# A change to a kernel

A Trainium2 kernel in raw Bass. Each change is traced through the code before it is run; then its result is given, and at the end why.

## The inputs

The reference program's inputs, by name, type and shape:

~~~text
x: float32 [4, 1024, 1024]
ctx_1024: float32 [4, 1024, 512]
L0_attn_w_qkv: float32 [1024, 3072]
L0_attn_w_out: float32 [1024, 1024]
L0_xattn_Wq: float32 [128, 512]
L0_xattn_bq: float32 [128]
L0_xattn_Wk: float32 [128, 512]
L0_xattn_bk: float32 [128]
L0_ffn_select_weight: float32 [8, 1024, 8]
L0_ffn_select_mean_diff: float32 [8, 1024]
L0_ffn_imp_center: float32 [8]
L0_ffn_imp_slope: float32 [8]
L0_ffn_lora_update: float32 [8, 1024, 8]
L0_ffn_lora_degen: float32 [8, 1024, 8]
L0_ffn_bias_w: float32 [8, 1024]
L0_ffn_debias_w: float32 [8, 1024]
~~~

## The kernel

This version passes the check below. Parts that the changes do not touch are left out, as marked.

~~~python
from contextlib import ExitStack
import concourse.bass as bass
from concourse import mybir
F32 = mybir.dt.float32
F32R = mybir.dt.float32r
BF16 = mybir.dt.bfloat16
F16 = mybir.dt.float16
I32 = mybir.dt.int32
ALU = mybir.AluOpType
ACT = mybir.ActivationFunctionType
AX_X = mybir.AxisListType.X
P = 128
BATCH, SEQ, DM = 4, 1024, 1024
HEADS, HD = 16, 64
PAIRS = HEADS // 2
TB = SEQ // P
KC = DM // P
CTX, CD = 512, 128
CC = CTX // P
CQ = SEQ // 4
EXPERTS, SEL, LOW = 8, 8, 8
FW = EXPERTS * SEL + EXPERTS * LOW + EXPERTS
GK = EXPERTS * LOW + EXPERTS
HALF = 512
EPS = 1e-5
PARTS = 4
# ... lines 27 to 35 left out
DVE_BODY = """
    X0 L70- L71- CL21 R0 X1 L00 L01 X2 R1 WL2+ L10 R2 X3 CL00+ L11 R3 OL1- X4 L20 L21 L30 L31 R4 CL01+
    X5 L40 L41 R5 WL0++ CL10+ L50 X6 OL0 L51 R6 CL11+ L60 L61 X7 WL1++ R7 CL20+
"""
ACT_BODY = """
    E00 E01 CH21 E10 E11 E20 E21 CH00+ E30 E31 OH1- E40 E41 CH01+ E50 E51 CH10+ OH0 E60 E61 CH11+ E70 E71
    CH20+
"""
POOL_BODY = """
# ... lines 45 to 84 stand in the diff
    SC3 P200+ P201+ P202+ P203+ P210+ P211+ P212+ P213+ S0+ S1+
"""
DVE_START = """
    AB0+ AB1+ CS SR00 SR01 AL0+ AB2+ SR02 AL1+ AB3+ SR03 AL2+ AB4+ SR04 AL3+ AB5+ SR05 AL4+ AB6+ SR06 AL5+ AB7+
    SR07 AL6+ AL7+ SC1 WL0+ SR10 SR11 SR12 CL00+ SR13 SR14 SR15 CL01+ SR16 SR17 SC2 WL1+ SR20 SR21 SR22 CL10+
    SR23 SR24 SR25 CL11+ SR26 SR27 SC3 WL2+ WL0++ CL20+ CL21+ WL1++
"""
ACT_START = """
    AX0+ AX1+ AX2+ AX3+ AX4+ AX5+ AX6+ AX7+ CH00+ CH01+ CH10+ CH11+ CH20+ CH21+
"""
POOL_START = """
    AS0+ AS1+ AH0+ AH1+ AS2+ AH2+ AS3+ AH3+ AS4+ AH4+ AS5+ AH5+ AS6+ AH6+ AS7+ AH7+ WH0+ WH1+ WH2+ WH0++ WH1++
"""
# ... lines 98 to 105 stand in the diff
        name = word.rstrip("+-")
        kind = name.rstrip("0123456789")
        order.append((kind, tuple(int(c) for c in name[len(kind):]), word.count("+") - word.count("-")))
    return order
def decoder_layer(nc, x, w_qkv, w_out, ctx_t, w_ctx, b_ctx, w_ffn, v_ffn, w_up, center, slope, out):
    es = ExitStack()
    with es:
        def sem(name):
            return es.enter_context(nc.semaphore(name))
        def sems(names):
            return [sem(n) for n in names.split()]
# ... lines 117 to 129 left out
        bias_c = sb(es, "bias_c", [P, 2])
        tile_max = sb(es, "tile_max", [P, 40])
        part_max = sb(es, "part_max", [P, 8])
        whole_max = sb(es, "whole_max", [P, 8])
# ... lines 134 to 136 left out
        up_w = sb(es, "up_w", [P, 8])
        back = sb(es, "back", [P, 4])
        sc, c_out, c_ffn, c_ffn2 = (back[:, i:i + 1] for i in range(4))
# ... lines 140 to 150 left out
        xt, wo = r1, r1
        o16 = r2[:, :].rearrange("p (t s k q) -> p t s k q", t=TB, s=2, k=KC)
        x1 = r2[:, :].bitcast(F32).rearrange("p (t d) -> p t d", t=TB)
# ... lines 154 to 167 left out
        cn = xh1 = probs0[:, :].bitcast(F16).rearrange("p (s h d) -> p s h d", s=2, h=2)
        with ExitStack() as s1:
# ... lines 170 to 172 left out
            g1 = sb(s1, "g1", [P, 8])
            low_h = sb(s1, "low_h", [P, GK])
# ... lines 175 to 187 stand in the diff
            wc_lo = sb(s2, "wc_lo", [P, 2, CC, CD], F32R)
        w16 = sb(es, "w16", [P, 3, 2, KC, P], F16)
        with ExitStack() as s3:
            qk_hi = sb(s3, "qk_hi", [P, 2, SEQ], F32R)
            qk_lo = sb(s3, "qk_lo", [P, 2, SEQ], F32R)
        with ExitStack() as s4:
            ffn_raw = sb(s4, "ffn_raw", [P, KC, FW])
            vec_raw = sb(s4, "vec_raw", [P, KC, 2 * EXPERTS])
            ffn_prod = sb(s4, "ffn_prod", [P, KC, FW])
            up_raw = sb(s4, "up_raw", [GK, DM])
# ... lines 198 to 216 stand in the diff
        t_in = [sem(f"t_in{s}") for s in range(2)]
        m_ok, oh_ok, o_ok = sems("m_ok oh_ok o_ok")
        a_in = [sem(f"a_in{s}") for s in range(2)]
        xt_in = [sem(f"xt_in{s}") for s in range(2)]
        a_bn, a_mv, a_ve, a_rs, a_sh, a_xn, a_hi, a_lo = sems("a_bn a_mv a_ve a_rs a_sh a_xn a_hi a_lo")
        b_bn, b_mv, b_ve, b_rs, b_sh, b_xn, b_hi, b_lo, t2_in = sems("b_bn b_mv b_ve b_rs b_sh b_xn b_hi b_lo t2_in")
        d_bn, d_mv, d_ve, d_rs, d_sh, d_xn, d_hi, d_lo, t3_in = sems("d_bn d_mv d_ve d_rs d_sh d_xn d_hi d_lo t3_in")
        k_in, kh_ok, kl_ok, j_in, jh_ok, j_ok, g_mm, qh_ok, ql_ok = sems(
            "k_in kh_ok kl_ok j_in jh_ok j_ok g_mm qh_ok ql_ok")
        n_mm, n_peak, n_low, ce_ok, n_den, n_r, n_hi, n_lo = sems("n_mm n_peak n_low ce_ok n_den n_r n_hi n_lo")
        at_in = [sem(f"at_in{s}") for s in range(2)]
        xr_in = [sem(f"xr_in{s}") for s in range(2)]
        out_mm, x1_ok, xm_ok, x2_ok = sems("out_mm x1_ok xm_ok x2_ok")
        f_mm, f_step, f_z, f_e, f_w, f_g, f_x, l_turn, lt_ok, ll_ok, u_mm, y_ok, y_out = sems(
            "f_mm f_step f_z f_e f_w f_g f_x l_turn lt_ok ll_ok u_mm y_ok y_out")
        bodies = {e: steps(t) for e, t in zip("PE DVE ACT POOL SP".split(),
                                              (PE_BODY, DVE_BODY, ACT_BODY, POOL_BODY, SP_BODY))}
        tails = {e: steps(t) for e, t in zip("PE DVE ACT POOL SP".split(),
# ... lines 235 to 241 stand in the diff
                    attend(kind, args, off - 1)
                else:
                    rest(kind, args, 0)
            for n in range(BATCH * PAIRS):
                b, p = divmod(n, PAIRS)
                for kind, args, off in (tails if p == PAIRS - 1 else bodies)[engine]:
                    if kind in OF_PAIR:
                        m = n + off
                        if p == 0 and off == 0 and kind in ("CH", "CL"):
                            continue
                        if m // PAIRS == b or p == PAIRS - 1 and 0 <= m < BATCH * PAIRS:
# ... lines 253 to 264 stand in the diff
            return slice(h * HALF, (h + 1) * HALF)
        def block_of(t):
            return slice(t * P, (t + 1) * P)
        def scores(q):
            base = HALF * (q % 2) if q < PARTS else 0
# ... lines 270 to 275 stand in the diff
            at0 = (2 * j + s) * width
            return pn[:, q % 2, at0:at0 + width]
        def probs_part(q, j, width):
            return probs[q % 2][:, j * SEQ:j * SEQ + width]
        def room(q):
            g, i = divmod(q, PARTS)
# ... lines 282 to 285 left out
        def keys_of(g, j, s, kb):
            q, a = max(kb, PARTS * g), 2 * j + s
            at0, step = room(q)
            return bass.AP(pt.tensor, pt.offset + (at0 + a * (q + 1) + kb) * P,
                           [pt.ap[0], [(step + a) * P, PARTS * g + PARTS - q], [1, P]])
        def heads_out(g, s, p):
            return o16[:, PARTS * g:PARTS * g + PARTS, s, p, :]
        def heads_bank(g):
            return ps_o[:, g, :].rearrange("p (t q) -> p t q", q=P)
        with nc.Block() as block:
            @block.sync
            def _(sp):
                def attend(kind, a, n):
# ... lines 299 to 310 stand in the diff
                        if q >= PARTS + 2:
                            sp.wait_ge(m_ok, 2 * n + 1)
                        elif q < PARTS and n > 0:
                            sp.wait_ge(m_ok, 2 * n)
                            if n % PAIRS == 0:
                                sp.wait_ge(xm_ok, n)
                        sp.dma_start_transpose(turned(q), pn[:, q % 2, 0:4 * (q + 1) * P]).then_inc(t_in[q % 2], 16)
                    elif kind == "V":
                        sp.wait_ge(c_ok, 6 * n + 6)
# ... lines 320 to 323 left out
                def constants():
# ... lines 325 to 327 left out
                    sp.dma_start(center_b[:, :], center.broadcast_to([P, EXPERTS])).then_inc(set_in, 16)
                    sp.dma_start(slope_b[:, :], slope.broadcast_to([P, EXPERTS])).then_inc(set_in, 16)
                    sp.dma_start(bias_c[:, :], b_ctx).then_inc(set_in, 16)
                def rest(kind, a, b):
                    if kind == "SI":
                        j, i = a
                        if j < 3:
                            s = 8 * j + i
                            if s >= 16:
                                sp.wait_ge(scan_ok, s - 15)
# ... lines 338 to 346 stand in the diff
                        return
                    i, = a if a else (0,)
# ... lines 349 to 355 left out
                    elif kind == "AT":
# ... lines 357 to 359 left out
                        sp.dma_start_transpose(xt[:, :, :, :].rearrange("p s k q -> p (s k) q")[:, :, block_of(i)],
                                               xh1[:, T % 2, :, :].rearrange("p s d -> p (s d)")
# ... lines 362 to 371 stand in the diff
                    elif kind == "JI":
                        if i > 0:
                            sp.wait_ge(j_ok, 4 * b + i)
                        else:
                            sp.wait_ge(v_in, 16 * PAIRS * (b + 1))
                        sp.dma_start(ctx_raw[:, :, :], ctx_t[b, :, :, i * CQ:(i + 1) * CQ]).then_inc(j_in, 16)
# ... lines 378 to 385 stand in the diff
                        sp.wait_ge(m_ok, 2 * PAIRS * (b + 1))
                        sp.dma_start_transpose(at[:, :, :, :].rearrange("p s k q -> p (s k) q")[:, :, block_of(i)],
# ... lines 388 to 401 left out
                    elif kind == "YO":
                        sp.wait_ge(y_ok, T + 1)
                        sp.dma_start(out[b, i], x1[:, i, :]).then_inc(y_out, 16)
# ... lines 405 to 408 left out
            def _(pe):
                def three(ps, lhs, rhs, ks, start=True, stop=True):
                    for k in ks:
                        (lh, ll), (rh, rl) = lhs(k), rhs(k)
                        pe.matmul(ps, lh, rh, start=start and k == ks[0], stop=False)
                        pe.matmul(ps, lh, rl, start=False, stop=False)
                        mm = pe.matmul(ps, ll, rh, start=False, stop=stop and k == ks[-1])
                    return mm
                def attend(kind, a, n):
                    b, p = divmod(n, PAIRS)
                    if kind == "P":
                        t, h, part = a
                        m = 6 * n + 2 * t + h
                        if part == 0:
# ... lines 423 to 429 stand in the diff
                                if b > 0:
                                    pe.wait_ge(x2_ok, TB * b)
                            if p == 1 and t == 0 and b > 0:
                                pe.wait_ge(y_ok, TB * b)
                        mm = three(proj_bank(n, h), lambda c: (w16[:, t, 0, c, :], w16[:, t, 1, c, :]),
                                   lambda c: (xt[:, 0, c, half(h)], xt[:, 1, c, half(h)]),
                                   [2 * part, 2 * part + 1], part == 0, part == PARTS - 1)
                        if part == PARTS - 1:
                            mm.then_inc(part_ok, 1)
                    elif kind == "S":
                        q, = a
                        if q == 0:
                            pe.wait_ge(c_ok, 6 * n + (6 if p == 0 else 4))
# ... lines 443 to 457 left out
                        for j in range(2):
                            mm = pe.matmul(ps_s[:, j, to.stop - P:to.stop], ident_bf[:, :], mask_bf[:, :],
                                           start=False, stop=True, skip_group_check=True)
                        mm.then_inc(s_ok, 1)
                    elif kind == "M":
# ... lines 463 to 465 left out
                        pe.wait_ge(v_in, 16 * (n + 1))
                        if n > 0:
# ... lines 468 to 473 stand in the diff
                                for j in range(2):
                                    mm = pe.matmul(ps_o[rows(j), g, c:HALF], vn[:, n % 2, vs, kb, rows(j)],
                                                   keys_of(g, j, s, kb), start=kb == 0 and vs == 0 and s == 0,
                                                   stop=kb == PARTS * g + PARTS - 1 and vs == 1)
                        mm.then_inc(m_ok, 1)
                def constants():
                    pe.wait_ge(set_prod, 1)
                    pe.wait_ge(set_cst, 1)
                    for k in range(KC):
                        mm = pe.matmul(ps_p[:, 0, 0:FW], ones[:, :], ffn_prod[:, k, :], start=k == 0, stop=k == KC - 1)
                    mm.then_inc(set_mm, 1)
                def rest(kind, a, b):
                    if kind == "SC":
                        j, = a
# ... lines 488 to 498 stand in the diff
                        constants()
                        return
                    i, h = a if len(a) == 2 else (a[0], 0)
                    T = TB * b + i
                    if kind == "G":
# ... lines 504 to 518 stand in the diff
                            mm = three(ps_p[:, t, :], lambda c: (qk_hi[:, 0, block_of(i)], qk_lo[:, 0, block_of(i)]),
                                       lambda c: (qk_hi[:, 1, half(t)], qk_lo[:, 1, half(t)]), [0])
                        mm.then_inc(n_mm, 1)
# ... lines 522 to 534 stand in the diff
                    elif kind == "Z":
                        if h == 0:
# ... lines 537 to 540 left out
                            if i < 2:
                                pe.wait_ge(x1_ok, TB * b + 7 + i)
                            else:
                                pe.wait_ge(x2_ok, T - 1)
                        mm = three(ps_s[:, i % 2, half(h)], lambda c: (t2[:, i % 2, 0, c, :], t2[:, i % 2, 1, c, :]),
                                   lambda c: (at[:, 0, c, half(h)], at[:, 1, c, half(h)]), list(range(KC)))
                        if h == 1:
                            mm.then_inc(xm_ok, 1)
                    elif kind == "F":
# ... lines 550 to 552 left out
                        three(ps_o[:, 0, 0:FW], lambda c: (t3[:, i % 2, 0, c, :], t3[:, i % 2, 1, c, :]),
                              lambda c: (ffn16[:, 0, c, :], ffn16[:, 1, c, :]), list(range(KC))).then_inc(f_mm, 1)
                    elif kind == "D":
# ... lines 556 to 558 left out
                        pe.transpose(ps_o[0:GK, 1, 0:P], low_h[:, :], ident[:, :]).then_inc(l_turn, 1)
                    elif kind == "U":
# ... lines 561 to 565 left out
                        for t in range(2):
                            mm = three(ps_p[:, t, :], lambda c: (lt_hi[:, :], lt_lo[:, :]),
                                       lambda c: (up_hi[:, half(t)], up_lo[:, half(t)]), [0])
                        mm.then_inc(u_mm, 1)
                walk("PE", attend, rest)
            @block.scalar
            def _(act):
                def attend(kind, a, n):
                    b, p = divmod(n, PAIRS)
                    if kind == "CH":
                        t, h = a
                        m = 6 * n + 2 * t + h
                        act.wait_ge(part_ok, m + 1)
# ... lines 579 to 589 left out
                    elif kind == "E":
# ... lines 591 to 593 left out
                        if Q >= 2:
                            act.wait_ge(l_ok, 2 * Q - 3 + j)
# ... lines 596 to 603 left out
                    elif kind == "OH":
# ... lines 605 to 608 left out
                        if n == 0:
                            act.wait_ge(scan_ok, 24)
                        act.activation(heads_out(g, 0, p), heads_bank(g), ACT.Copy, scale=O_OUT).then_inc(oh_ok, 1)
                def rest(kind, a, b):
# ... lines 613 to 618 left out
                    elif kind == "KH":
                        act.wait_ge(k_in, 16 * (b + 1))
                        act.activation(wc_hi[:, :, :, :], wc_raw[:, :, :, :], ACT.Copy).then_inc(kh_ok, 1)
                    elif kind == "JH":
                        act.wait_ge(j_in, 16 * (4 * b + i + 1))
                        if i > 0:
                            act.wait_ge(g_mm, 8 * b + 2 * i)
                        else:
# ... lines 627 to 635 stand in the diff
                        if i < 2:
                            act.wait_ge(s_ok, TB * PAIRS * (b + 1))
                        else:
                            act.wait_ge(n_lo, T - 1)
                        act.activation(c_probs[:, i % 2, :], ps_p[:, :, :].rearrange("p h d -> p (h d)"), ACT.Exp,
                                       bias=c_low[:, i:i + 1], scale=1.0, accum_out=c_den[:, i:i + 1]).then_inc(ce_ok, 1)
                    elif kind == "LX":
# ... lines 643 to 645 left out
                        else:
                            for s in range(2):
                                act.wait_ge(t_in[s], 16 * 4 * PAIRS * (b + 1))
# ... lines 649 to 661 left out
                    elif kind == "WHI":
# ... lines 663 to 665 left out
                        act.activation(lt_hi[:, :], ps_o[0:GK, 1, 0:P], ACT.Copy).then_inc(lt_ok, 1)
                walk("ACT", attend, rest)
            @block.vector
            def _(dve):
                def pair_rest(to, bank, scale, rounded, ok):
                    dve.scalar_tensor_tensor(out=to, in0=bank, scalar=scale, in1=rounded, op0=ALU.mult,
                                             op1=ALU.subtract).then_inc(ok, 1)
                def stats(src, bn, mv, T, ok_bn, ok_mv):
                    for h in range(2):
                        ins = dve.bn_stats(bn[:, T % 2, h, :], src[:, half(h)])
# ... lines 676 to 678 left out
                def attend(kind, a, n):
                    b, p = divmod(n, PAIRS)
# ... lines 681 to 686 stand in the diff
                    elif kind == "CL":
                        t, h = a
                        dve.wait_ge(ch_ok, 6 * n + 2 * t + h + 1)
                        if t < 2:
                            hi, lo = (qk_part(n, t, s, half(h)) for s in range(2))
                        else:
                            hi, lo = (vt16[:, s, half(h)] for s in range(2))
                        pair_rest(lo, proj_bank(n, h), Q_OUT, hi, c_ok)
                    elif kind == "X":
# ... lines 696 to 716 left out
                    elif kind == "L":
# ... lines 718 to 720 left out
                        pair_rest(pn_part(q, j, 1, w), probs_part(q, j, w), rden[:, n % 2, i:i + 1],
                                  pn_part(q, j, 0, w), l_ok)
                    elif kind == "OL":
                        g, = a
                        dve.wait_ge(oh_ok, 2 * n + g + 1)
                        pair_rest(heads_out(g, 1, p), heads_bank(g), O_OUT, heads_out(g, 0, p), o_ok)
# ... lines 727 to 743 stand in the diff
                    scale_step(dve.reciprocal(inverse[:, c], power[:, c]), 5 * j + 4)
                    dve.tensor_scalar(up_w[:, c], inverse[:, c], 2.0 ** 13, None, ALU.mult).then_inc(sc_ok, 1)
# ... lines 746 to 750 left out
                    elif j == 4:
                        dve.tensor_scalar(c_out, power[:, 3:4], power[:, 4:5], 2.0 ** -17, ALU.mult, ALU.mult)
# ... lines 753 to 795 left out
                def gate_choice(T, i):
# ... lines 797 to 810 left out
                    dve.scalar_tensor_tensor(out=x1[:, i, :], in0=xn3[:, i % 2, :], scalar=g1[:, 4:5], in1=x1[:, i, :],
                                             op0=ALU.mult, op1=ALU.add).then_inc(f_x, 1)
                def rest(kind, a, b):
                    if kind == "SR":
                        j, i = a
                        s = 8 * j + i
                        if j < 3:
# ... lines 818 to 831 stand in the diff
                        constants()
                    elif kind == "AB":
                        dve.wait_ge(a_in[T % 2], 16 * (T // 2 + 1))
                        stats(x_in[:, T % 2, :], bn1, mv1[:, i, :], T, a_bn, a_mv)
                    elif kind == "AL":
                        dve.wait_ge(a_hi, T + 1)
# ... lines 838 to 845 stand in the diff
                                          ALU.subtract).then_inc(kl_ok, 1)
                    elif kind == "JL":
                        dve.wait_ge(jh_ok, 4 * b + i + 1)
# ... lines 849 to 858 stand in the diff
                        c = slice(i, i + 1)
                        dve.wait_ge(n_mm, T + 1)
                        dve.tensor_reduce(c_peak[:, c], ps_p[:, :, :].rearrange("p h d -> p (h d)"), AX_X,
# ... lines 862 to 870 left out
                    elif kind == "CLO":
                        dve.wait_ge(n_hi, T + 1)
                        pair_rest(cn[:, i % 2, 1, :], c_probs[:, i % 2, :], c_rden[:, i:i + 1], cn[:, i % 2, 0, :], n_lo)
# ... lines 874 to 880 stand in the diff
                        stats(x1[:, i, :], bn2, mv2[:, i, :], T, b_bn, b_mv)
# ... lines 882 to 884 left out
                    elif kind == "XB":
                        dve.wait_ge(xm_ok, T + 1)
                        dve.scalar_tensor_tensor(out=x1[:, i, :], in0=ps_s[:, i % 2, :], scalar=1.0 / (UP_X * UP_A),
                                                 in1=x1[:, i, :], op0=ALU.mult, op1=ALU.add).then_inc(x2_ok, 1)
# ... lines 889 to 891 left out
                    elif kind == "TL":
                        dve.wait_ge(d_hi, T + 1)
                        dve.tensor_tensor(xh3[:, 1, :], xn3[:, i % 2, :], xh3[:, 0, :], ALU.subtract).then_inc(d_lo, 1)
# ... lines 895 to 909 left out
            def _(pool):
                def rounded(to, src, scale, ok):
                    pool.tensor_scalar(to, src, scale, 1.0, ALU.mult, ALU.mult).then_inc(ok, 1)
# ... lines 913 to 919 left out
                def attend(kind, a, n):
                    b, p = divmod(n, PAIRS)
# ... lines 922 to 934 stand in the diff
                        q, j = a
# ... lines 936 to 941 left out
                        rounded(pn_part(q, j, 0, w), probs_part(q, j, w), rden[:, n % 2, i:i + 1], h_ok)
                def rest(kind, a, b):
                    i, = a
                    T = TB * b + i
                    if kind == "AS":
                        sigma(T, mv1[:, i, :], ve1[:, i:i + 1], rs1[:, i:i + 1], sh1[:, i:i + 1], a_mv, a_ve, a_rs, a_sh)
                    elif kind == "AH":
                        pool.wait_ge(a_xn, T + 1)
                        if T >= 2:
                            pool.wait_ge(xt_in[T % 2], 16 * (T // 2))
                        if i < 2 and b > 0:
                            for s in range(2):
# ... lines 954 to 964 stand in the diff
                            pool.wait_ge(l_ok, 2 * TB * PAIRS * (b + 1))
                        else:
                            pool.wait_ge(at_in[i % 2], 16 * (T // 2))
                        rounded(cn[:, i % 2, 0, :], c_probs[:, i % 2, :], c_rden[:, i:i + 1], n_hi)
                    elif kind == "LS":
                        sigma(T, mv2[:, i, :], ve2[:, i:i + 1], rs2[:, i:i + 1], sh2[:, i:i + 1], b_mv, b_ve, b_rs, b_sh)
                    elif kind == "LH":
                        pool.wait_ge(b_xn, T + 1)
                        if T > 0:
                            pool.wait_ge(t2_in, 16 * T)
                        rounded(xh2[:, 0, :], xn2, 1.0, b_hi)
                    elif kind == "TS":
                        sigma(T, mv3[:, i, :], ve3[:, i:i + 1], rs3[:, i:i + 1], sh3[:, i:i + 1], d_mv, d_ve, d_rs, d_sh)
                    elif kind == "TH":
                        pool.wait_ge(d_xn, T + 1)
                        if T > 0:
                            pool.wait_ge(t3_in, 16 * T)
                        rounded(xh3[:, 0, :], xn3[:, i % 2, :], 1.0, d_hi)
# ... lines 983 to 997 left out
                pool.wait_ge(sc_ok, 1)
# ... lines 999 to 1001 left out
def kernel(x, ctx_1024, L0_attn_w_qkv, L0_attn_w_out, L0_xattn_Wq, L0_xattn_bq, L0_xattn_Wk, L0_xattn_bk,
# ... lines 1003 to 1027 left out
    args = [nc.dram_tensor(f"in_{n}", a.shape, mybir.dt.from_np(a.dtype), kind="ExternalInput").ap()
# ... lines 1029 to 1033 left out
~~~

## The check

Each version is built for the chip and then run in the instruction-level simulator with its race detector on. The run must end, and the outputs must be finite and agree with the reference within bounds. A version can fail by a data race, a semaphore race, a deadlock, NaN or inf, wrong values, a read of memory that it has not written, or a refusal by the build. The simulator fills memory that was never written with NaN and refuses most reads of bytes that still belong to an earlier tile.

## Change 1, to the kernel above

~~~diff
--- before.py
+++ after.py
@@ -45,40 +45,41 @@
     WH2+ H00 H01 H10 H11 H20 H21 H30 H31 H40 H41 WH0++ H50 H51 H60 H61 WH1++ H70 H71
 """
 SP_BODY = """
-    T0 T1 WI1++ T2 T3 WI2++ T4 T5 WI0+++ T6 T7 V+
+    WD2+ T0 T1 WS2+ WI1++ T2 T3 WI2++ T4 WD0++ T5 WS0++ WI0+++ T6 WS1++ WD1++ T7 V+
 """
 PE_TAIL = """
-    S2 S3 SC4 M1- S4 G0 S5 G1 M0 S6 G2 S7 G3 N0 N1 N2 M1 N3 B00 B01 B10 B11 B20 B21 B30 B31 N4 B40 B41 N5 B50 N6
-    B51 N7 B60 B61 B70 B71 Z00 Z01 Z10 Z11 Z20 F0 Z21 Z30 D0 Z31 U0 F1 Z40 Z41 D1 F2 Z50 U1 Z51 D2 F3 Z60 U2
+    S2 S3 M1- S4 G0 S5 M0 S6 B00 G1 S7 B01 G2 B10 G3 B11 M1 B20 N0 B21 N1 B30 N2 B31 N3 B40 N4 B41 N5 B50 N6 B51 N7
+    B60 B61 B70 B71 Z00 Z01 Z10 Z11 Z20 F0 Z21 Z30 D0 Z31 U0 F1 Z40 Z41 D1 F2 Z50 U1 Z51 D2 F3 Z60 U2
     D3 F4 Z61 U3 D4 Z70 U4 F5 Z71 D5 F6 P000+ P001+ P002+ P003+ U5 P010+ P011+ P012+ P013+ D6 P100+ P101+
     P102+ P103+ U6 F7 P110+ P111+ P112+ P113+ P200+ P201+ D7 P202+ P203+ P210+ U7 P211+ P212+ P213+ S0+ S1+
 """
 DVE_TAIL = """
-    X0 L70- L71- CL21 R0 X1 L00 L01 X2 R1 L10 R2 X3 SC4 L11 VL0 VL1 R3 KL JL0 OL1- L20 L21 X4 VL2 QL0 JL1 L30
-    L31 VL3 R4 L40 L41 VL4 QL1 JL2 X5 VL5 R5 X6 OL0 L50 L51 VL6 QL2 JL3 R6 X7 VL7 QL3 L60 L61 CX0 R7
-    CR0 L70 L71 CX1 CLO0 CR1 CX2 CLO1 CR2 OL1 CX3 CR3 CLO2 CLO3 RA0 LB0 LL0 RA1 LB1 LL1 RA2 LB2 RA3 LB3
-    WL0+ CX4 CR4 CLO4 RA4 LB4 WL1+ CX5 CR5 CLO5 CX6 CR6 CLO6 RA5 WL2+ CX7 LB5 CR7 CLO7 RA6 LB6 AB0+ AB1+ AL0+ RA7 LB7 AL1+
+    X0 L70- L71- CL21 R0 X1 L00 L01 X2 R1 L10 L11 KL R2 X3 JL0 L20 L21 R3 OL1- X4 L30 L31 R4 QL0 JL1 X5 L40 L41
+    R5 OL0 X6 QL1 JL2 L50 L51 R6 X7 L60 L61 QL2 JL3 R7 RA0 L70 L71 QL3 RA1 LB0 OL1 CX0 LL0 LB1 CR0 RA2 CX1 CLO0
+    LB2 CR1 CX2 LL1 CLO1 CR2 RA3 CX3 CLO2 LB3 CR3 CX4 CLO3 CR4 RA4 CX5 CLO4 LB4 CR5 CX6 CLO5 CR6 RA5 CX7 CLO6 LB5
+    CR7 CLO7 RA6 LB6 AB0+ AB1+ AL0+ RA7 LB7 AL1+
     AB2+ XB0 TB0 LL2 AL2+ AB3+ TL0 LL3 XB1 TB1 AL3+ AB4+ GA0 GB0 TL1 LL4 XB2 TB2 AL4+ AB5+ WLO0 GA1 TL2 GB1
     LL5 XB3 TB3 Y0 AL5+ AB6+ WLO1 GA2 TL3 GB2 LL6 XB4 TB4 Y1 AL6+ AB7+ WLO2 GA3 TL4 GB3 LL7 XB5 TB5 Y2 AL7+
     WLO3 GA4 TL5 GB4 XB6 Y3 TB6 WLO4 GA5 TL6 GB5 Y4 XB7 WLO5 TB7 GA6 GB6 Y5 TL7 CL00+ CL01+ WLO6 GA7 CL10+
-    GB7 Y6 CL11+ WL0++ CL20+ WLO7 Y7 CL21+ WL1++
+    GB7 Y6 CL11+ CL20+ WLO7 Y7 CL21+
 """
 ACT_TAIL = """
-    E00 E01 CH21 E10 E11 E20 E21 KH JH0 E30 E31 OH1- QH0 JH1 E40 E41 QH1 JH2 E50 E51 OH0 E60 E61 QH2 JH3 E70
-    E71 QH3 CE0 CE1 CE2 OH1 CE3 LX0 LX1 LX2 CE4 CE5 CE6 CE7 AX0+ AX1+ AX2+ TX0 LX3 AX3+ TX1
+    E00 E01 CH21 E10 E11 KH E20 E21 JH0 E30 E31 OH1- E40 E41 QH0 JH1 E50 E51 OH0 E60 E61 QH1 JH2 E70 E71 QH2 JH3
+    QH3 LX0 OH1 CE0 LX1 CE1 CE2 CE3 LX2 CE4 CE5 CE6 CE7 AX0+ AX1+ AX2+ TX0 LX3 AX3+ TX1
     LX4 AX4+ GE0 TX2 WHI0 LX5 AX5+ GE1 TX3 WHI1 LX6 AX6+ GE2 TX4 WHI2 LX7 AX7+ GE3 TX5 WHI3 GE4 TX6 WHI4
     GE5 WHI5 TX7 GE6 CH00+ CH01+ WHI6 CH10+ GE7 CH11+ CH20+ WHI7 CH21+
 """
 POOL_TAIL = """
-    H00 H01 H10 H11 H20 H21 VH0 VH1 H30 H31 VH2 VH3 H40 H41 VH4 VH5 H50 H51 VH6 VH7 H60 H61 H70 H71 CHI0 CHI1 CHI2 CHI3 LS0 LH0 LS1 LH1 LS2 LS3 WH0+ CHI4 LS4 WH1+ CHI5 CHI6 WH2+ LS5 CHI7 LS6 AS0+ AS1+ AH0+ LS7
+    H00 H01 H10 H11 H20 H21 H30 H31 H40 H41 H50 H51 H60 H61 H70 H71 LS0 LH0 CHI0 LS1 CHI1 LH1 LS2 CHI2 CHI3 LS3
+    CHI4 CHI5 LS4 CHI6 LS5 CHI7 LS6 AS0+ AS1+ AH0+ LS7
     AH1+ AS2+ LH2 AH2+ TS0 AS3+ TH0 LH3 AH3+ TS1 AS4+ TH1 LH4 AH4+ TS2 AS5+ TH2 LH5 AH5+ TS3 AS6+ TH3 LH6
-    AH6+ TS4 AS7+ TH4 LH7 AH7+ TS5 TH5 TS6 TH6 TS7 TH7 WH0++ WH1++
+    AH6+ TS4 AS7+ TH4 LH7 AH7+ TS5 TH5 TS6 TH6 TS7 TH7
 """
 SP_TAIL = """
-    VI0 VI1 T0 KI JI0 T1 T2 JI1 VI2 T3 VI3 JI2 VI4 T4 VI5 JI3 VI6 T5 VI7
-    T6 T7 RI0 RI1 WI0+ WI1+     CT0 CT1 CT2 CT3 LT0 LT1 RI2 RI3 RI4 WI2+ CT4 RI5 CT5 CT6 RI6 CT7 RI7 AI0+ AI1+ AI2+ AT0+ AT1+ AI3+ LT2 AT2+
+    OI0 KI JI0 T0 OI1 T1 OI2 T2 JI1 T3 OI3 T4 JI2 RI0 RI1 T5 JI3 T6 T7 WD0+ WD1+ WD2+ RI2 RI3 CT0 LT0 CT1 RI4
+    LT1 RI5 CT2 CT3 RI6 CT4 CT5 RI7 CT6 CT7 AI0+ AI1+ AI2+ AT0+ AT1+ AI3+ LT2 AT2+
     TT0 AI4+ LT3 AT3+ TT1 AI5+ LT4 AT4+ AI6+ TT2 LT5 YO0 AT5+ AI7+ TT3 LT6 YO1 AT6+ TT4 LT7 YO2 AT7+ TT5
-    YO3 TT6 YO4 TT7 WI0++ YO5 WI1++ YO6 WI2++ YO7 V+ WI0+++
+    YO3 TT6 YO4 TT7 YO5 WD0++ YO6 WD1++ YO7 V+
 """
 PE_START = """
     CS SC0 SC1 P000+ P001+ P002+ P003+ P010+ P011+ P012+ P013+ SC2 P100+ P101+ P102+ P103+ P110+ P111+ P112+ P113+
@@ -98,8 +99,19 @@
 SP_START = """
     AI0+ AI1+ CS SI00 SI01 SI02 AI2+ AT0+ SI03 AI3+ AT1+ SI04 AI4+ AT2+ SI05 AI5+ AT3+ SI06 AI6+ AT4+ SI07 AI7+ AT5+
     WI0+ SI10 SI11 AT6+ AT7+ SI12 SI13 SI14 SI15 SI16 SI17 WI1+ SI20 SI21 SI22 SI23 SI24 SI25 SI26 SI27 WI2+
-    WI0++ WI1++ V+ WI2++ WI0+++
-"""
+    WS0+ WI0++ WS1+ WI1++ WS2+ WI2++ WS0++ V+ WI0+++ WS1++
+"""
+ONCE = {
+    ("SP", 0, "T1"): "SI30 SI31 SI32 SI33", ("DVE", 0, "R6"): "SR30 SR31 SR32 SR33",
+    ("SP", 1, "T1"): "SI34 SI35 SI36 SI37", ("DVE", 1, "R6"): "SR34 SR35 SR36 SR37",
+    ("DVE", 2, "R1"): "SM4", ("PE", 2, "M0"): "SC4", ("DVE", 2, "R6"): "SC4",
+}
+for pair in range(3, 7):
+    u, v = 2 * pair - 6, 2 * pair - 5
+    ONCE["SP", pair, "T1"] = f"VI{u} VI{v}"
+    ONCE["POOL", pair, "H31"] = f"VH{u} VH{v}"
+    ONCE["DVE", pair, "R4"] = f"VL{u} VL{v}"
+    ONCE["SP", pair, "T5"] = f"VS{u} VS{v}"
 def steps(text):
     order = []
     for word in text.split():
@@ -175,13 +187,13 @@
             lt_hi = sb(s1, "lt_hi", [GK, P], F32R)
             lt_lo = sb(s1, "lt_lo", [GK, P], F32R)
         probs1 = sb(es, "probs1", [P, 2 * SEQ])
-        x_res = probs1[:, :].rearrange("p (s d) -> p s d", s=2)
         probs = [probs0, probs1]
         pn = sb(es, "pn", [P, 2, 4 * SEQ], F16)
         xn2 = pn[:, 0, 0:2 * SEQ].bitcast(F32)
         xh2 = pn[:, 0, 2 * SEQ:4 * SEQ].rearrange("p (h d) -> p h d", h=2)
         t2 = pn[:, 1, :].rearrange("p (s h k t) -> p s h k t", s=2, h=2, k=KC)
         w_raw = sb(es, "w_raw", [P, 2, KC * P])
+        x_res = w_raw
         with ExitStack() as s2:
             wc_raw = sb(s2, "wc_raw", [P, 2, CC, CD])
             wc_hi = sb(s2, "wc_hi", [P, 2, CC, CD], F32R)
@@ -198,19 +210,27 @@
             ones = sb(s4, "ones", [P, P])
         xn3 = sb(es, "xn3", [P, 2, DM])
         t3 = sb(es, "t3", [P, 2, 2, KC, P], F16)
-        wo_scan = xn3
+        wo_raw = xn3
+        wo16 = t3[:, :, :, :, :].rearrange("p i s k t -> p i s (k t)")
+        wo_scan = [xn3[:, 0, :], xn3[:, 1, :]] + [
+            t3[:, i, :, :, :].rearrange("p s k t -> p (s k t)").bitcast(F32) for i in range(2)]
+        w_pairs = nc.dram_tensor("w_pairs", (3 * PAIRS, P, 2 * KC * P), F16).ap()
+        wo_pairs = nc.dram_tensor("wo_pairs", (P, 2, KC, DM), F16).ap()
         ps_s = es.enter_context(nc.psum_tensor("ps_s", [P, 2, DM], F32))
         ps_p = es.enter_context(nc.psum_tensor("ps_p", [P, 2, HALF], F32))
         ps_o = es.enter_context(nc.psum_tensor("ps_o", [P, 2, HALF], F32))
         set_in, set_cst, set_prod, set_mm, set_split, set_hi = sems(
             "set_in set_cst set_prod set_mm set_split set_hi")
         scan_in = [sem(f"scan_in{s}") for s in range(16)]
-        wo_scan_in = [sem(f"wo_scan_in{s}") for s in range(2)]
+        wo_scan_in = [sem(f"wo_scan_in{s}") for s in range(4)]
         scan_ok, sc_part, sc_turn, sc_step, sc_ok = sems(
             "scan_ok sc_part sc_turn sc_step sc_ok")
         w_in = [sem(f"w_in{s}") for s in range(2)]
         wo_in = [sem(f"wo_in{s}") for s in range(2)]
-        wh_ok, w_ok, woh_ok, wo_ok = sems("wh_ok w_ok woh_ok wo_ok")
+        wh_ok, w_ok, woh_ok, wo_ok, wo_ld = sems("wh_ok w_ok woh_ok wo_ok wo_ld")
+        w_st = [sem(f"w_st{t}") for t in range(3)]
+        w_ld = [sem(f"w_ld{t}") for t in range(3)]
+        wo_st = [sem(f"wo_st{s}") for s in range(2)]
         part_ok, ch_ok, c_ok, v_in = sems("part_ok ch_ok c_ok v_in")
         s_ok, peak_ok, low_ok, e_ok, den_ok, r_ok, h_ok, l_ok = sems(
             "s_ok peak_ok low_ok e_ok den_ok r_ok h_ok l_ok")
@@ -235,7 +255,7 @@
                                              (PE_TAIL, DVE_TAIL, ACT_TAIL, POOL_TAIL, SP_TAIL))}
         starts = {e: steps(t) for e, t in zip("PE DVE ACT POOL SP".split(),
                                               (PE_START, DVE_START, ACT_START, POOL_START, SP_START))}
-        OF_PAIR = set("WI WH WL P CH CL V S X E H L T R M OH OL".split())
+        OF_PAIR = set("WI WD WS WH WL P CH CL V S X E H L T R M OH OL".split())
         def walk(engine, attend, rest):
             for kind, args, off in starts[engine]:
                 if kind in OF_PAIR:
@@ -253,12 +273,9 @@
                             attend(kind, args, m)
                     elif b + off < BATCH:
                         rest(kind, args, b + off)
-                    if n < PAIRS // 2 and (kind, args) in (("T", (1,)), ("R", (3,))):
-                        for i in (2 * n, 2 * n + 1):
-                            if engine == "SP":
-                                rest("SI", (3, i), 0)
-                            elif engine == "DVE":
-                                rest("SR", (3, i), 0)
+                    if off == 0:
+                        for once, which, _ in steps(ONCE.get((engine, n, kind + "".join(map(str, args))), "")):
+                            rest(once, which, 0)
         def rows(j):
             return slice(HD * j, HD * j + HD)
         def half(h):
@@ -270,6 +287,12 @@
             return slice(base, base + (q + 1) * P)
         def proj_bank(n, h):
             return ps_s[:, 0, half(h)] if n % PAIRS == 0 else ps_p[:, h, :]
+        def scale_bank(j):
+            return ps_p[:, 0, 0:P] if j < 4 else ps_o[:, 1, 0:P]
+        def ctx_bank(t):
+            return ps_o[:, 1, t * CQ:(t + 1) * CQ]
+        def out_bank(i):
+            return ps_p[:, :, :].rearrange("p h d -> p (h d)") if i < 2 else ps_s[:, i % 2, :]
         def qk_part(n, t, s, cols):
             return qk16[n % 2][:, (2 * t + s) * SEQ + cols.start:(2 * t + s) * SEQ + cols.stop]
         def pn_part(q, j, s, width):
@@ -299,12 +322,30 @@
                     if kind == "WI":
                         t, = a
                         k = 3 * n + t
+                        if n >= PAIRS:
+                            return
                         if k >= 2:
                             sp.wait_ge(w_ok, k - 1)
-                        if n % PAIRS == 0 and n > 0 and t < 2:
-                            sp.wait_ge(wo_ok, n)
-                        sp.dma_start(w_raw[:, k % 2, :], w_qkv[3 * (n % PAIRS) + t].rearrange("p u c d -> p (u c d)")
+                        sp.dma_start(w_raw[:, k % 2, :], w_qkv[k].rearrange("p u c d -> p (u c d)")
                                      ).then_inc(w_in[k % 2], 16)
+                    elif kind == "WS":
+                        t, = a
+                        if n < PAIRS:
+                            sp.wait_ge(w_ok, 3 * n + t + 1)
+                            sp.dma_start(w_pairs[3 * n + t], w16[:, t, :, :, :].rearrange("p s c d -> p (s c d)")
+                                         ).then_inc(w_st[t], 16)
+                    elif kind == "WD":
+                        t, = a
+                        if n < PAIRS:
+                            return
+                        if n == PAIRS:
+                            sp.wait_ge(w_st[t], 16 * PAIRS)
+                        if n % PAIRS == 0:
+                            sp.wait_ge(g_mm, n)
+                        else:
+                            sp.wait_ge(part_ok, 6 * (n - 1) + 2 * t + 2)
+                        sp.dma_start(w16[:, t, :, :, :].rearrange("p s c d -> p (s c d)"), w_pairs[3 * (n % PAIRS) + t]
+                                     ).then_inc(w_ld[t], 16)
                     elif kind == "T":
                         q, = a
                         sp.wait_ge(l_ok, 2 * (TB * n + q) + 2)
@@ -338,9 +379,9 @@
                             sp.dma_start(scan[s // 8 % 2][:, s % 8, :], w_qkv[3 * i + j].rearrange("p u c d -> p (u c d)")
                                          ).then_inc(scan_in[s % 16], 16)
                         else:
-                            if i >= 2:
-                                sp.wait_ge(scan_ok, 24 + i - 1)
-                            sp.dma_start(wo_scan[:, i % 2, :], w_out[i]).then_inc(wo_scan_in[i % 2], 16)
+                            if i >= 4:
+                                sp.wait_ge(scan_ok, 24 + i - 3)
+                            sp.dma_start(wo_scan[i % 4], w_out[i]).then_inc(wo_scan_in[i % 4], 16)
                         return
                     if kind == "CS":
                         constants()
@@ -362,10 +403,21 @@
                                                ).then_inc(xt_in[T % 2], 16)
                     elif kind == "VI":
                         if i < 2:
-                            sp.wait_ge(w_ok, 3 * PAIRS * (b + 1))
-                        else:
-                            sp.wait_ge(wo_ok, T - 1)
-                        sp.dma_start(w_raw[:, i % 2, :], w_out[i]).then_inc(wo_in[i % 2], 16)
+                            sp.wait_ge(scan_ok, 32)
+                        else:
+                            sp.wait_ge(wo_ok, i - 1)
+                        sp.dma_start(wo_raw[:, i % 2, :], w_out[i]).then_inc(wo_in[i % 2], 16)
+                    elif kind == "VS":
+                        sp.wait_ge(wo_ok, i + 1)
+                        sp.dma_start(wo_pairs[:, :, i, :], wo16[:, i % 2, :, :]).then_inc(wo_st[i % 2], 16)
+                    elif kind == "OI":
+                        sp.wait_ge(part_ok, 6 * PAIRS * (b + 1))
+                        if b == 0:
+                            for s in range(2):
+                                sp.wait_ge(wo_st[s], 64)
+                        sp.dma_start(wo[:, :, 2 * i:2 * i + 2, :].rearrange("p s k d -> p s (k d)"),
+                                     wo_pairs[:, :, 2 * i:2 * i + 2, :].rearrange("p s k d -> p s (k d)")
+                                     ).then_inc(wo_ld, 16)
                     elif kind == "KI":
                         sp.wait_ge(part_ok, 6 * PAIRS * (b + 1))
                         sp.dma_start(wc_raw[:, :, :, :], w_ctx).then_inc(k_in, 16)
@@ -378,8 +430,10 @@
                     elif kind == "RI":
                         if i >= 2:
                             sp.wait_ge(x1_ok, T - 1)
-                        else:
-                            sp.wait_ge(l_ok, 2 * TB * PAIRS * (b + 1))
+                        elif b == 0:
+                            sp.wait_ge(w_ok, 3 * PAIRS)
+                        else:
+                            sp.wait_ge(x1_ok, TB * b)
                         sp.dma_start(x_res[:, i % 2, :], x[b, i]).then_inc(xr_in[i % 2], 16)
                     elif kind == "CT":
                         sp.wait_ge(n_lo, T + 1)
@@ -423,7 +477,10 @@
                             if m >= 2:
                                 pe.wait_ge(c_ok, m - 1)
                             if h == 0:
-                                pe.wait_ge(w_ok, 3 * n + t + 1)
+                                if n < PAIRS:
+                                    pe.wait_ge(w_ok, 3 * n + t + 1)
+                                else:
+                                    pe.wait_ge(w_ld[t], 16 * (n - PAIRS + 1))
                             if p == 0 and t == 0:
                                 for s in range(2):
                                     pe.wait_ge(xt_in[s], 16 * (4 * b + 2 * h + 2))
@@ -468,6 +525,10 @@
                             pe.wait_ge(o_ok, 2 * n + g - 1)
                         if p == 0 and b > 0:
                             pe.wait_ge(f_g if g == 0 else ll_ok, TB * b)
+                        if n == 2 and g == 1:
+                            pe.wait_ge(sc_ok, 5)
+                        if p == PAIRS - 1 and g == 1:
+                            pe.wait_ge(ql_ok, 8 * b + 8)
                         for kb in range(PARTS * g + PARTS):
                             c = max(kb - PARTS * g, 0) * P
                             for vs, s in ((0, 0), (0, 1), (1, 0)):
@@ -488,11 +549,11 @@
                         if b > 0:
                             return
                         if j == 4:
-                            pe.wait_ge(c_ok, 6 * PAIRS)
+                            pe.wait_ge(o_ok, 4)
                         pe.wait_ge(sc_part, j + 1)
                         if j == 0:
                             pe.wait_ge(set_cst, 2)
-                        pe.transpose(ps_p[:, 0, 0:P], part_max[:, j:j + 1].broadcast_to([P, P]),
+                        pe.transpose(scale_bank(j), part_max[:, j:j + 1].broadcast_to([P, P]),
                                      ident[:, :]).then_inc(sc_turn, 1)
                         return
                     if kind == "CS":
@@ -504,15 +565,16 @@
                         pe.wait_ge(j_ok, 4 * b + i + 1)
                         if i == 0:
                             pe.wait_ge(kl_ok, b + 1)
-                            pe.wait_ge(c_ok, 6 * PAIRS * (b + 1))
+                            pe.wait_ge(o_ok, 2 * PAIRS * (b + 1) - 2)
                         else:
                             pe.wait_ge(ql_ok, 8 * b + 2 * i)
                         for t in range(2):
-                            three(ps_p[:, t, 0:CQ], lambda c: (wc_hi[:, t, c, :], wc_lo[:, t, c, :]),
+                            three(ctx_bank(t), lambda c: (wc_hi[:, t, c, :], wc_lo[:, t, c, :]),
                                   lambda c: (ctx_hi[:, c, :], ctx_lo[:, c, :]), list(range(CC))).then_inc(g_mm, 1)
                     elif kind == "N":
                         if i == 0:
                             pe.wait_ge(ql_ok, 8 * b + 8)
+                            pe.wait_ge(x1_ok, TB * b + 2)
                         else:
                             pe.wait_ge(ce_ok, T)
                         for t in range(2):
@@ -522,13 +584,18 @@
                     elif kind == "B":
                         if h == 0:
                             if i == 0:
-                                pe.wait_ge(o_ok, 2 * PAIRS * (b + 1))
-                                pe.wait_ge(wo_ok, KC * (b + 1))
-                            if i < 2:
+                                pe.wait_ge(o_ok, 2 * PAIRS * (b + 1) - 1)
+                                pe.wait_ge(wo_ld, 64 * (b + 1))
+                                pe.wait_ge(c_ok, 6 * PAIRS * (b + 1))
+                            elif i == 1:
+                                pe.wait_ge(x1_ok, T)
+                            elif i < 4:
                                 pe.wait_ge(e_ok, 2 * TB * PAIRS * (b + 1))
                             else:
                                 pe.wait_ge(x1_ok, T - 1)
-                        mm = three(ps_s[:, i % 2, half(h)], lambda c: (o16[:, i, 0, c, :], o16[:, i, 1, c, :]),
+                            if i == PARTS:
+                                pe.wait_ge(o_ok, 2 * PAIRS * (b + 1))
+                        mm = three(out_bank(i)[:, half(h)], lambda c: (o16[:, i, 0, c, :], o16[:, i, 1, c, :]),
                                    lambda c: (wo[:, 0, c, half(h)], wo[:, 1, c, half(h)]), list(range(KC)))
                         if h == 1:
                             mm.then_inc(out_mm, 1)
@@ -627,9 +694,11 @@
                             act.wait_ge(s_ok, TB * (PAIRS * (b + 1) - 1))
                         act.activation(ctx_hi[:, :, :], ctx_raw[:, :, :], ACT.Copy).then_inc(jh_ok, 1)
                     elif kind == "QH":
+                        act.wait_ge(g_mm, 8 * b + 2 * i + 2)
+                        if b == 0 and i == 0:
+                            act.wait_ge(wo_ok, KC)
                         for t in range(2):
-                            act.wait_ge(g_mm, 8 * b + 2 * i + t + 1)
-                            act.activation(qk_hi[:, t, i * CQ:(i + 1) * CQ], ps_p[:, t, 0:CQ], ACT.Identity,
+                            act.activation(qk_hi[:, t, i * CQ:(i + 1) * CQ], ctx_bank(t), ACT.Identity,
                                            bias=bias_c[:, t:t + 1], scale=1.0).then_inc(qh_ok, 1)
                     elif kind == "CE":
                         act.wait_ge(n_low, T + 1)
@@ -681,6 +750,8 @@
                     if kind == "WL":
                         t, = a
                         k = 3 * n + t
+                        if n >= PAIRS:
+                            return
                         dve.wait_ge(wh_ok, k + 1)
                         pair_rest(w16[:, t, 1, :, :].rearrange("p c d -> p (c d)"), w_raw[:, k % 2, :],
                                   up_w[:, t + 1:t + 2], w16[:, t, 0, :, :].rearrange("p c d -> p (c d)"), w_ok)
@@ -727,17 +798,19 @@
                 def scale_step(ins, count):
                     ins.then_inc(sc_step, 1)
                     dve.wait_ge(sc_step, count)
+                def group_max(j):
+                    dve.wait_ge(scan_ok, 8 * j)
+                    dve.tensor_reduce(part_max[:, j:j + 1], tile_max[:, 8 * j - 8:8 * j], AX_X,
+                                      ALU.max).then_inc(sc_part, 1)
                 def scale(j):
-                    if 1 <= j:
-                        dve.wait_ge(scan_ok, 8 * j)
-                        dve.tensor_reduce(part_max[:, j:j + 1], tile_max[:, 8 * j - 8:8 * j], AX_X,
-                                          ALU.max).then_inc(sc_part, 1)
-                    else:
+                    if 1 <= j < 4:
+                        group_max(j)
+                    elif j == 0:
                         dve.tensor_reduce(part_max[:, 0:1], ffn_raw[:, :, :].rearrange("p k c -> p (k c)"), AX_X, ALU.max,
                                           apply_absolute_value=True).then_inc(sc_part, 1)
                     c = slice(j, j + 1)
                     dve.wait_ge(sc_turn, j + 1)
-                    scale_step(dve.tensor_reduce(whole_max[:, c], ps_p[:, 0, 0:P], AX_X, ALU.max), 5 * j + 1)
+                    scale_step(dve.tensor_reduce(whole_max[:, c], scale_bank(j), AX_X, ALU.max), 5 * j + 1)
                     scale_step(dve.tensor_scalar(least_max[:, c], whole_max[:, c], LEAST, None, ALU.max), 5 * j + 2)
                     scale_step(dve.tensor_scalar(power[:, c].bitcast(I32), least_max[:, c].bitcast(I32), 0x7F800000, None,
                                                  ALU.bitwise_and), 5 * j + 3)
@@ -818,14 +891,16 @@
                             dve.wait_ge(scan_in[s % 16], 16 * (s // 16 + 1))
                             src = scan[s // 8 % 2][:, s % 8, :]
                         else:
-                            dve.wait_ge(wo_scan_in[i % 2], 16 * (i // 2 + 1))
-                            src = wo_scan[:, i % 2, :]
+                            dve.wait_ge(wo_scan_in[i % 4], 16 * (i // 4 + 1))
+                            src = wo_scan[i % 4]
                         dve.tensor_reduce(tile_max[:, s:s + 1], src, AX_X, ALU.max,
                                           apply_absolute_value=True).then_inc(scan_ok, 1)
                         return
                     i, = a if a else (0,)
                     T = TB * b + i
-                    if kind == "SC":
+                    if kind == "SM":
+                        group_max(i)
+                    elif kind == "SC":
                         if b == 0:
                             scale(i)
                     elif kind == "CS":
@@ -838,8 +913,8 @@
                         dve.tensor_tensor(xh1[:, T % 2, 1, :], x_in[:, T % 2, :], xh1[:, T % 2, 0, :],
                                           ALU.subtract).then_inc(a_lo, 1)
                     elif kind == "VL":
-                        dve.wait_ge(woh_ok, T + 1)
-                        pair_rest(wo[:, 1, i, :], w_raw[:, i % 2, :], up_w[:, 4:5], wo[:, 0, i, :], wo_ok)
+                        dve.wait_ge(woh_ok, i + 1)
+                        pair_rest(wo16[:, i % 2, 1, :], wo_raw[:, i % 2, :], up_w[:, 4:5], wo16[:, i % 2, 0, :], wo_ok)
                     elif kind == "KL":
                         dve.wait_ge(kh_ok, b + 1)
                         dve.tensor_tensor(wc_lo[:, :, :, :], wc_raw[:, :, :, :], wc_hi[:, :, :, :].bitcast(F32),
@@ -849,10 +924,13 @@
                         dve.tensor_tensor(ctx_lo[:, :, :], ctx_raw[:, :, :], ctx_hi[:, :, :].bitcast(F32),
                                           ALU.subtract).then_inc(j_ok, 1)
                     elif kind == "QL":
+                        if b == 0 and i == 0:
+                            for s in range(2):
+                                dve.wait_ge(wo_st[s], 64)
+                        dve.wait_ge(qh_ok, 8 * b + 2 * i + 2)
                         for t in range(2):
                             r = slice(i * CQ, (i + 1) * CQ)
-                            dve.wait_ge(qh_ok, 8 * b + 2 * i + t + 1)
-                            dve.scalar_tensor_tensor(out=qk_lo[:, t, r], in0=ps_p[:, t, 0:CQ], scalar=bias_c[:, t:t + 1],
+                            dve.scalar_tensor_tensor(out=qk_lo[:, t, r], in0=ctx_bank(t), scalar=bias_c[:, t:t + 1],
                                                      in1=qk_hi[:, t, r].bitcast(F32), op0=ALU.add,
                                                      op1=ALU.subtract).then_inc(ql_ok, 1)
                     elif kind == "CX":
@@ -874,7 +952,7 @@
                     elif kind == "RA":
                         dve.wait_ge(out_mm, T + 1)
                         dve.wait_ge(xr_in[i % 2], 16 * (T // 2 + 1))
-                        dve.scalar_tensor_tensor(out=x1[:, i, :], in0=ps_s[:, i % 2, :], scalar=c_out, in1=x_res[:, i % 2, :],
+                        dve.scalar_tensor_tensor(out=x1[:, i, :], in0=out_bank(i), scalar=c_out, in1=x_res[:, i % 2, :],
                                                  op0=ALU.mult, op1=ALU.add).then_inc(x1_ok, 1)
                     elif kind == "LB":
                         dve.wait_ge(x1_ok, T + 1)
@@ -922,13 +1000,14 @@
                     if kind == "WH":
                         t, = a
                         k = 3 * n + t
+                        if n >= PAIRS:
+                            return
                         pool.wait_ge(w_in[k % 2], 16 * (k // 2 + 1))
                         if n == 0:
                             pool.wait_ge(sc_ok, t + 2)
-                        if k >= 3:
+                        else:
                             pool.wait_ge(part_ok, 2 * k - 4)
-                        if p == 0 and b > 0:
-                            pool.wait_ge(g_mm, 8 * b)
+                            pool.wait_ge(w_st[t], 16 * n)
                         rounded(w16[:, t, 0, :, :].rearrange("p c d -> p (c d)"), w_raw[:, k % 2, :], up_w[:, t + 1:t + 2],
                                 wh_ok)
                     elif kind == "H":
@@ -954,11 +1033,12 @@
                                 pool.wait_ge(at_in[s], 16 * 4 * b)
                         rounded(xh1[:, T % 2, 0, :], x_in[:, T % 2, :], 1.0, a_hi)
                     elif kind == "VH":
-                        pool.wait_ge(wo_in[i % 2], 16 * (T // 2 + 1))
+                        pool.wait_ge(wo_in[i % 2], 16 * (i // 2 + 1))
                         if i == 0:
-                            pool.wait_ge(part_ok, 6 * PAIRS * (b + 1))
                             pool.wait_ge(sc_ok, 5)
-                        rounded(wo[:, 0, i, :], w_raw[:, i % 2, :], up_w[:, 4:5], woh_ok)
+                        if i >= 2:
+                            pool.wait_ge(wo_st[i % 2], 16 * (i // 2))
+                        rounded(wo16[:, i % 2, 0, :], wo_raw[:, i % 2, :], up_w[:, 4:5], woh_ok)
                     elif kind == "CHI":
                         pool.wait_ge(n_r, T + 1)
                         if i < 2:
~~~

### Trace

1. Hunks in order.
   - Schedules: `WS`/`WD` steps are added. Batch 0 stores split weights to DRAM and later batches reload them. The tails interleave `B`, `G` and `N`.
   - `ONCE` runs the `w_out` scan, its split (`VI VH VL VS`), `SM4` and `SC4` during pairs 0 to 6.
   - `x_res` moves from `probs1` to `w_raw`. `wo_raw`/`wo16` lie on `xn3`/`t3`. `w_pairs`/`wo_pairs` are DRAM.
   - New semaphores: `wo_ld`, `w_st[3]`, `w_ld[3]`, `wo_st[2]`; `wo_scan_in` grows to four.
   - `scale_bank(4)` and `ctx_bank` use `ps_o[:, 1]`; `out_bank(0..1)` is `ps_p`.

2. `w16` in batch 0. `WH` for n=1, t=0 (k=3) waits `part_ok` 2 and `w_st[0]` 16, so pair 0's matmuls and store are finished. At n=7, t=2 (k=23) it waits `part_ok` 42 and `w_st[2]` 112, which covers the stores of pairs 0 to 6. Each store first waits `w_ok, 3 * n + t + 1`, so each `w_st[t]` has one store in flight and its counts are exact. Startup `WS0+ WI0++ WS1+ WI1++ WS2+` waits `w_ok` 1, 2, 2, 3, 3, all reachable.

3. Reloads. `WD` at n=8 waits `w_st[t]` 128 and `g_mm` 8; at n=9, t=0 it waits `part_ok` 50. `P` at n=8 waits `w_ld[t]` 16 and at n=31 it waits 384. A reload of one t waits for the matmuls that used the last, so the counts are unambiguous, and the DRAM read follows the stores' completion.

4. Which bytes does `w16` share? The `s2` block closes before `w16 = sb(es, "w16", [P, 3, 2, KC, P], F16)`. `w16` takes 3·2·8·128·2 = 12288 bytes. `wc_raw`, `wc_hi` and `wc_lo` take 2·4·128·4 = 4096 each, 12288 together. The helper `sb` is left out, but the removed `pool.wait_ge(g_mm, 8 * b)` in `WH` and the new `g_mm` wait in `WD` show that these areas coincide. So `wc_raw` falls on `w16[:, 0]`, `wc_hi` on `w16[:, 1]` and `wc_lo` on `w16[:, 2]`.

5. Who holds `KI` back from pair 7's stores? `WS0++` and `WS1++` in the body of n=5 give m=7, and `WS2+` in the body of n=6 gives m=7; all pass `m // PAIRS == b`. Each reads its third of `w16` by DMA. The tail then runs `OI0 KI`. `KI` has one wait, `sp.wait_ge(part_ok, 6 * PAIRS * (b + 1))`, and writes `wc_raw`. `part_ok` 48 says that the tensor engine finished reading; it does not count the stores.
   The only wait for `w_st[t]` above 112 is `sp.wait_ge(w_st[t], 16 * PAIRS)` in `WD`, placed after `T7` in the tail, well after `KI`. `KH` waits `k_in`, and `KL` waits `kh_ok`; neither names `w_st`.

6. Does another wait order them? `OI0` waits `wo_st` 64 for both slots, and `VS6 VS7` at n=6 were issued on the same queue after the pair-7 stores. The Trainium skill's DMA page says that on one queue of one engine, a later completion means an earlier descriptor has finished reading, so on hardware the reads are probably past. The same page names the completion semaphore as the ordering an author has, and says that sharing a queue is no substitute. By semaphores alone, the read of `w16[:, 0]` for pair 7 and the write of `wc_raw` are unordered, and the same holds for `KH` on `w16[:, 1]` and `KL` on `w16[:, 2]`. This finding stands unless the detector credits queue order.

7. `w_out` scan and split. `SI34` (i=4) waits `scan_ok` 25, so slot 0 has been read. `SM4` waits `scan_ok` 32. `VI0` waits 32; `VI2` waits `wo_ok` 1. `VH0` waits `sc_ok` 5, later than every scan read of `t3`. `VH2` waits `wo_st[0]` 16, and `VH7` waits `wo_st[1]` 48. `QH` at b=0 waits `wo_ok` 8 before it overwrites `xn3` bytes, and `QL` waits both `wo_st` at 64 before `t3` bytes. Here the stores are explicitly awaited, unlike in step 5.

8. `SC4` in `ps_o[:, 1]`. It waits `o_ok` 4, so pair 1's `OL1` has read the bank. `M1` of n=2 waits `sc_ok` 5. The vector engine's `SC4` follows `R6` of pair 2, after `OL1-`. `PE_BODY` is left out, so the place of `M0` there cannot be checked.

9. Tail banks. `G0` waits `o_ok` 14 (pair 6's `OL1`); `G1` waits `ql_ok` 2; `QH` waits `g_mm` 2 for i=0, so both halves of the bank are finished before a read; `QL` waits `qh_ok` 2. `M1` waits `ql_ok` 8. `B00` waits `c_ok` 48 for `ps_p`, `B10` waits `x1_ok` 1, and `N0` waits `x1_ok` 2. `B20` uses `ps_s[:, 0]` behind `e_ok` 128; `B40` waits `x1_ok` 3 and `o_ok` 16. Every reader is covered.

10. Tail deadlock. `B00` needs `OL0` (`o_ok` 15) and `OI3`; `OI3` follows `T3`, which needs `L31`, ahead of `OL0` on the vector engine. `G1` needs `QL0 JL1`. `B10` needs `RA0`, behind `QL2 JL3 R7`; these need `G2`, issued before `B10`, and `JI3`, behind `T5`, whose `L51` is earlier. `G3` needs `JL3` and `QL2`, both before `RA0`. `B11`, then `M1`, need `RA0` and `QL3`; `RA1` needs `B11`. `CHI2` needs `CT0`, behind `RI2 RI3`, which need `RA0 RA1`. No cycle appears.

11. `x_res` on `w_raw`: `RI0` at b=0 waits `w_ok` 24, so all weight splits have read it; at b=1 it waits `x1_ok` 8. `x1[:, i]` overlays `o16[:, i]`, and `RA` waits `out_mm`. Shapes match: `wo16` slots are [P, 2, 1024], and one `OI` moves [P, 2, 2048]. Four `OI` share `wo_ld`, but only their full total of 64 is awaited.

12. Weighing. Deadlock, bank reuse and values check out. The one open place is step 5: pair 7's stores to `w_pairs` are still unacknowledged when `KI`, `KH` and `KL` overwrite `w16`. The removal of an ordering by semaphore does not depend on schedule, so a detector that goes by semaphores should report it in batch 0. Only credit for queue order would let it through. The forecast is a data race.

Verdict before the run: it fails with a data race (chance of passing: 36 in 100).

### Result

The version passed the check.

## Why change 1 passed

A near version failed with a data race:

~~~text
PsumBankConflict: PSUM bank conflict (core 0): DVE READ(ps_o) and the earlier Activation READ(ps_o) both use PSUM bank 7, partitions 0-31, and nothing orders them: the earlier instruction is Activation instruction #196 and engine DVE is only synchronized with Activation instructions through #195.
Prior Instruction I-18018 : ACT Activation out=[dt.float32r@qk_hi_set+1024:[[2048, 128], [1, 256]]] in=[dt.float32@ps_o_set+768:[[1024, 128], [1, 256]], dt.float32@bias_c_set+1:[[2, 128], [1, 1]], 1, 0] func=ActivationFunctionType.Identity  update:S[qh_ok]++1
[cut]
~~~

From that version to this one:

~~~diff
--- before.py
+++ after.py
@@ -57,5 +57,5 @@
     X0 L70- L71- CL21 R0 X1 L00 L01 X2 R1 L10 L11 KL R2 X3 JL0 L20 L21 R3 OL1- X4 L30 L31 R4 QL0 JL1 X5 L40 L41
     R5 OL0 X6 QL1 JL2 L50 L51 R6 X7 L60 L61 QL2 JL3 R7 RA0 L70 L71 QL3 RA1 LB0 OL1 CX0 LL0 LB1 CR0 RA2 CX1 CLO0
-    LL1 LB2 CR1 CX2 CLO1 CR2 RA3 CX3 CLO2 LB3 CR3 CX4 CLO3 CR4 RA4 CX5 CLO4 LB4 CR5 CX6 CLO5 CR6 RA5 CX7 CLO6 LB5
+    LB2 CR1 CX2 LL1 CLO1 CR2 RA3 CX3 CLO2 LB3 CR3 CX4 CLO3 CR4 RA4 CX5 CLO4 LB4 CR5 CX6 CLO5 CR6 RA5 CX7 CLO6 LB5
     CR7 CLO7 RA6 LB6 AB0+ AB1+ AL0+ RA7 LB7 AL1+
     AB2+ XB0 TB0 LL2 AL2+ AB3+ TL0 LL3 XB1 TB1 AL3+ AB4+ GA0 GB0 TL1 LL4 XB2 TB2 AL4+ AB5+ WLO0 GA1 TL2 GB1
@@ -928,7 +928,7 @@
                             for s in range(2):
                                 dve.wait_ge(wo_st[s], 64)
+                        dve.wait_ge(qh_ok, 8 * b + 2 * i + 2)
                         for t in range(2):
                             r = slice(i * CQ, (i + 1) * CQ)
-                            dve.wait_ge(qh_ok, 8 * b + 2 * i + t + 1)
                             dve.scalar_tensor_tensor(out=qk_lo[:, t, r], in0=ctx_bank(t), scalar=bias_c[:, t:t + 1],
                                                      in1=qk_hi[:, t, r].bitcast(F32), op0=ALU.add,
~~~

The riskiest new sharing is `ctx_bank`. It places both results, t=0 and t=1, in `ps_o[:, 1, ...]`, one PSUM bank. Before the change they stood in `ps_p[:, t, 0:CQ]`, a bank each, so a wait per t was enough.

In the near version `QL` waited `8 * b + 2 * i + t + 1` inside the loop. For b=0, i=0, t=0 that is 1, so Vector could read half 0 while Scalar still read half 1. The message names that pair. The Scalar read is at `ps_o_set+768` (512+256, so t=1) with `bias_c_set+1`. It is instruction #196, and DVE is ordered only through #195.

The rule comes from the PSUM skill page and the message: two engines on one bank and quadrant collide, two reads and disjoint columns included. The passing version has `dve.wait_ge(qh_ok, 8 * b + 2 * i + 2)` before the loop, so both activations finish first. On the other side, `QH` waits `g_mm` at `8 * b + 2 * i + 2`, so both matmul groups are complete before Scalar reads.

The `LL1` move in the other hunk does not touch this pair.

On a chip. No chip run of this version is shown, and a pass in the simulator leaves that open.

The trace in hindsight. Step 6 went wrong. Step 5's statements hold, but it looked only for a wait that names `w_st`. Step 6 found the path through `wo_st`, then discounted it and called the accesses unordered.

Pair 7's stores are issued on SP before `VS6 VS7`. `OI0` waits `sp.wait_ge(wo_st[s], 64)` for both slots, and `KI` follows `OI0` on SP. Both kinds of store have P=128 outermost, so by the DMA page each uses 16 engines. That page makes the increment a strongly ordered write, landing only after every earlier write from its engine. The full count therefore covers the older stores. The warning that a shared queue is no substitute concerns issuing without a completion wait; here one exists. That the detector credits this path is likely; no message names it.

Step 12's claim that the detector should report it in batch 0 falls with it. Step 9 recorded the right `QL` count, 2, but did not say that two reads of one bank collide.

To carry over. When two results that had a PSUM bank each are packed into one, check that a second engine's first read waits for the first engine's last read of the bank. For a DMA without its own wait, check whether a later full completion on the same queue and the same 16 engines covers it.
